# A change to a kernel

A Trainium2 kernel in Tile for eight cores. Each change is traced through the code before it is run; then its result is given, and at the end why.

## The inputs

From the reference program:

~~~python
kernel_name = 'mk_hybrid_d1_jaxref_r8_34913c'
~~~

The reference program's inputs, by name, type and shape, before any split over the cores:

~~~text
L0_attn_a_x: bfloat16 [16, 256, 128]
L0_attn_a_rms_w: bfloat16 [128]
L0_attn_a_in_W: bfloat16 [128, 512]
L0_attn_a_in_b: bfloat16 [512]
L0_attn_a_conv_w: bfloat16 [256, 4]
L0_attn_a_conv_b: bfloat16 [256]
L0_attn_a_A_log: bfloat16 [256, 16]
L0_attn_a_dbc_W: bfloat16 [256, 48]
L0_attn_a_dbc_b: bfloat16 [48]
L0_attn_a_dup_W: bfloat16 [16, 256]
L0_attn_a_dup_b: bfloat16 [256]
L0_attn_a_out_W: bfloat16 [256, 128]
L0_attn_a_out_b: bfloat16 [128]
L0_attn_b_W_in: bfloat16 [512, 128]
L0_attn_b_b_in: bfloat16 [512]
L0_attn_b_W_out: bfloat16 [128, 128]
L0_attn_b_b_out: bfloat16 [128]
L0_ffn_gate_w: bfloat16 [16, 128]
L0_ffn_expert_bias: bfloat16 [16]
L0_ffn_w_gate: bfloat16 [16, 128, 128]
L0_ffn_w_up: bfloat16 [16, 128, 128]
L0_ffn_w_down: bfloat16 [16, 128, 128]
L0_ffn_shared_gate_w: bfloat16 [128, 128]
L0_ffn_shared_up_w: bfloat16 [128, 128]
L0_ffn_shared_down_w: bfloat16 [128, 128]
~~~

## The kernel

This version passes the check below.

~~~python
import numpy as np
import ml_dtypes
import concourse.bass as bass
from concourse import mybir
BF = mybir.dt.bfloat16
F32 = mybir.dt.float32
HF = mybir.dt.float16
ALU = mybir.AluOpType
AF = mybir.ActivationFunctionType
AX = mybir.AxisListType.X
ET = mybir.EngineType
SILU, LNEXP, SQRT = "silu_and_others", "natural_log_exp_and_others", "sqrt_and_others"
def input_shard_spec():
    return {"L0_attn_a_x": (("core_a", "core_b", "hbm"), None, None)}
def kernel(tc, ins, outs):
    nc = tc.nc
    V, S, G, T, Q = nc.vector, nc.scalar, nc.gpsimd, nc.tensor, nc.sync
    bf = ml_dtypes.bfloat16
    NB, NT, E = 2, 256, 16
    x_in = ins["L0_attn_a_x"]
    out = outs[0]
    ident_d = nc.inline_tensor(np.eye(128, dtype=np.float32).astype(bf), name="ident_c")
    cst = tc.sbuf_pool(name="cst", bufs=1)
    wk = tc.sbuf_pool(name="wk", bufs=2)
    one = tc.sbuf_pool(name="one", bufs=1)
    pw = tc.psum_pool(name="pw", bufs=6)
    pa = tc.psum_pool(name="pa", bufs=2)
    with cst as cst, wk as wk, one as one, pw as pw, pa as pa, \
            tc.manual_schedule(engines={ET.Activation, ET.SP, ET.DVE, ET.Pool, ET.PE}), \
            nc.allow_low_precision("bf16 operands, fp32 accumulation"), \
            nc.allow_non_contiguous_dma(reason="small parameter loads"):
        x0s = []
        for b in range(NB):
            x0 = cst.tile([128, 2, 128], BF, name=f"x0_{b}")
            Q.dma_start(out=x0[:], in_=x_in[b, :, :].rearrange("(p c) d -> p c d", c=2))
            x0s.append(x0)
        ident = cst.tile([128, 128], BF, name="ident")
        S.dma_start(out=ident[:], in_=ident_d[:, :])
        inW = cst.tile([128, 512], BF, name="inW")
        S.dma_start(out=inW[:], in_=ins["L0_attn_a_in_W"][:, :])
        cwb = wk.tile([128, 256, 4], BF, name="cwb", tag="hc", bufs=4)
        S.dma_start(out=cwb[:], in_=ins["L0_attn_a_conv_w"][:, :].unsqueeze(0).to_broadcast([128, 256, 4]))
        def col(name, key, n):
            t = cst.tile([128, n], BF, name=name)
            Q.dma_start(out=t[:], in_=ins[key][:].rearrange("(n p) -> p n", p=128))
            return t
        rmsw_b = col("rmsw_b", "L0_attn_a_rms_w", 1)
        inb_b = col("inb_b", "L0_attn_a_in_b", 4)
        cvb_b = col("cvb_b", "L0_attn_a_conv_b", 2)
        cwn_b = cst.tile([128, 2, 4], BF, name="cwn_b")
        G.dma_start(out=cwn_b[:], in_=ins["L0_attn_a_conv_w"][:, :].rearrange("(h p) k -> p h k", p=128))
        dbcW = cst.tile([128, 2, 49], BF, name="dbcW")
        V.memset(dbcW[:], 0.0)
        dsrc = ins["L0_attn_a_dbc_W"][:, :].rearrange("(h p) n -> p h n", p=128)
        S.dma_start(out=dbcW[:, :, 0:16], in_=dsrc[:, :, 0:16])
        S.dma_start(out=dbcW[:, :, 17:49], in_=dsrc[:, :, 16:48])
        dbcb = cst.tile([49, 1], BF, name="dbcb")
        V.memset(dbcb[:], 1.0)
        Q.dma_start(out=dbcb[0:16, :], in_=ins["L0_attn_a_dbc_b"][0:16].rearrange("(n o) -> n o", o=1))
        Q.dma_start(out=dbcb[17:49, :], in_=ins["L0_attn_a_dbc_b"][16:48].rearrange("(n o) -> n o", o=1))
        dupW = cst.tile([17, 256], BF, name="dupW")
        S.dma_start(out=dupW[0:16, :], in_=ins["L0_attn_a_dup_W"][:, :])
        S.dma_start(out=dupW[16:17, :], in_=ins["L0_attn_a_dup_b"][:].rearrange("(o n) -> o n", o=1))
        alog = cst.tile([128, 2, 16], BF, name="alog")
        Q.dma_start(out=alog[:], in_=ins["L0_attn_a_A_log"][:, :].rearrange("(h p) n -> p h n", p=128))
        def bcrow(name, key, n, eng=Q):
            t = cst.tile([128, n], BF, name=name)
            eng.dma_start(out=t[:], in_=ins[key][:].unsqueeze(0).to_broadcast([128, n]))
            return t
        outb = bcrow("outb", "L0_attn_a_out_b", 128, S)
        outW = cst.tile([128, 2, 128], BF, name="outW")
        mhalf = cst.tile([128, 4], F32, name="mhalf")
        G.memset(mhalf[:], -0.5)
        ones1 = cst.tile([1, 128], BF, name="ones1")
        identh = cst.tile([128, 128], HF, name="identh")
        rmsw = cst.tile([128, 1], F32, name="rmsw")
        Wc = cst.tile([128, 4, 256], HF, name="Wc")
        inb = cst.tile([128, 4], F32, name="inb")
        cwn = cst.tile([128, 2, 4], F32, name="cwn")
        corr = cst.tile([128, 2, 3], F32, name="corr")
        x1b = cst.tile([128, 2], F32, name="x1b")
        dbcbf = cst.tile([49, 1], F32, name="dbcbf")
        negA = cst.tile([128, 2, 16], F32, name="negA")
        WT = {nm: cst.tile([128, 17, 128], BF, name=nm + "_T") for nm in ("w_gate", "w_up", "w_down")}
        WinT = cst.tile([128, 512], BF, name="WinT")
        WoT = cst.tile([128, 128], BF, name="WoT")
        gwT = cst.tile([128, 16], BF, name="gwT")
        eb2 = cst.tile([128, 16], F32, name="eb2")
        bin_r = cst.tile([1, 512], BF, name="bin_r")
        late = {}
        def late_loads():
            Q.dma_start(out=outW[:], in_=ins["L0_attn_a_out_W"][:, :].rearrange("(h p) n -> p h n", p=128))
            late["ebias"] = bcrow("ebias", "L0_ffn_expert_bias", 16)
            late["bout"] = bcrow("bout", "L0_attn_b_b_out", 128)
            Q.dma_start(out=bin_r[:], in_=ins["L0_attn_b_b_in"][:].rearrange("(o n) -> o n", o=1))
            Q.dma_start_transpose(out=gwT[:], in_=ins["L0_ffn_gate_w"][:, :])
            for nm in ("w_gate", "w_up", "w_down"):
                Q.dma_start_transpose(out=WT[nm][:, 16, :], in_=ins["L0_ffn_shared_" + nm[2:] + "_w"][:, :])
                Q.dma_start_transpose(out=WT[nm][:, 0:16, :].rearrange("d e i -> d (e i)"),
                                      in_=ins["L0_ffn_" + nm][:, :, :].rearrange("e i d -> (e i) d"))
            Q.dma_start_transpose(out=WinT[:], in_=ins["L0_attn_b_W_in"][:, :])
            Q.dma_start_transpose(out=WoT[:], in_=ins["L0_attn_b_W_out"][:, :])
        AF_ = cst.tile([128, 2, 2 * 16 * 32 + 2], BF, name="AQK")
        AQ = AF_[:, 0, 2:1026].rearrange("p (c h r) -> p c h r", c=2, h=16)
        AK = AF_[:, 1, 0:1024].rearrange("p (c h r) -> p c h r", c=2, h=16)
        Vgs = [cst.tile([128, 2, 16, 9], BF, name=f"Vg{b}") for b in range(NB)]
        class Ev:
            t = None
            def set(self, dt=0.0):
                self.t = now[0] + dt
        now = [0.0]
        free = {"V": 0.0, "A": 0.0, "P": 0.0, "T": 0.0}
        table = [None]
        streams = []
        def use_table(nm):
            if nm and table[0] != nm:
                S.preload_act_table_set(nm)
                table[0] = nm
        slots = {"bx": [0.0] * 3, "hc": [0.0] * 4, "adec": [0.0] * 6, "dist": [0.0] * 4}
        def piece(eng, dur, delay=0.0, ev=(), tab=None, need=None, pe=0.0, pr=None, shy=0.0):
            durs = dur if isinstance(dur, tuple) else (dur,)
            return (eng, durs, delay, tuple(ev), tab, need, pe, pr, shy)
        def release(nm):
            slots[nm].append(now[0])
        def fork(gen, prio, t=None):
            st = [prio, gen, now[0] if t is None else t, None]
            st[3] = next(gen, None)
            if st[3] is not None:
                streams.append(st)
        def streams_prio(prio):
            cur[0][0] = prio
        cur = [None]
        def pump():
            while streams:
                best = None
                for st in streams:
                    eng, durs, delay, evs, tab, need, pe, pr, shy = st[3]
                    if any(e.t is None for e in evs) or (need and not slots[need]):
                        continue
                    ready = max([st[2]] + [e.t for e in evs]) + delay
                    if need:
                        ready = max(ready, min(slots[need]))
                    pend = 0.0
                    if pe:
                        pend = max(ready, free["T"]) + pe
                        ready = max(ready, pend + 0.06)
                    opts = []
                    for e, d in zip(eng, durs):
                        b = max(ready, free[e])
                        sw = 0.0
                        if e == "A" and tab and table[0] != tab:
                            b = max(ready, free[e] + 1.3)
                            sw = 1.3
                        opts.append((b + d + (shy if e == "A" else 0.0), b, e, sw, b + d))
                    _, b, e, sw, end = min(opts)
                    if pr == 0 and sw:
                        continue
                    pr = st[0] if pr is None else pr
                    hold = ((1.0 if e == "A" else 0.5) * (end - b) + sw) * (pr - 1) if e != "T" else 0.7 * (pr - 1)
                    key = (round(b + hold, 2), pr, end)
                    if best is None or key < best[0]:
                        best = (key, st, b, end, e, pend)
                if best is None:
                    raise RuntimeError("no stream can go on")
                _, st, b, end, e, pend = best
                if st[3][5]:
                    slots[st[3][5]].remove(min(slots[st[3][5]]))
                if e == "A":
                    use_table(st[3][4])
                free[e] = end
                if pend:
                    free["T"] = pend
                now[0] = end
                st[2] = pend or end
                cur[0] = st
                try:
                    st[3] = st[1].send(e)
                except StopIteration:
                    streams.remove(st)
        def late_memsets():
            G.memset(ones1[:], 1.0)
            G.memset(AF_[:], 0.0)
            G.memset(AQ[:, :, :, 10:12], 1.0)
            G.memset(AK[:, :, :, 8:10], 0.25)
            for b in range(NB):
                G.memset(Vgs[b][:], 1.0)
        def ln_stats(x, nm, rows):
            st = wk.tile([128, 2, 6], F32, name="st" + nm)
            mv = wk.tile([128, 2, 2], F32, name="mv" + nm)
            for c in range(2):
                V.bn_stats(out=st[:, c, :], in_=x[:, c, :])
            for c in range(2):
                V.bn_aggr(out=mv[:, c, :], in_=st[:, c, :])
            n = len(rows)
            ve = wk.tile([128, 2, n], F32, name="ve" + nm)
            for i, (mu, ad) in enumerate(rows):
                V.tensor_scalar(out=ve[:, :, i:i + 1], in0=mv[:, :, 1:2], scalar1=mu, scalar2=ad, op0=ALU.mult, op1=ALU.add)
            rs = wk.tile([128, 2, n], F32, name="rs" + nm)
            G.tensor_tensor(out=rs[:].rearrange("p c n -> p (c n)"), in0=ve[:].rearrange("p c n -> p (c n)"),
                            in1=mhalf[:, 0:2 * n], op=ALU.pow)
            return mv, rs
        def normed(x, mv, rs, i, nm, dt=HF):
            t = wk.tile([128, 2, 128], dt, name=nm, bufs=1 if dt == F32 else 2)
            eng = G if dt == F32 else V
            for c in range(2):
                eng.tensor_scalar(out=t[:, c, :], in0=x[:, c, :], scalar1=mv[:, c, 0:1], scalar2=rs[:, c, i:i + 1],
                                op0=ALU.subtract, op1=ALU.mult)
            return t
        def transp2(src, nm):
            ps = pw.tile([128, 2, 128], HF, name="tps" + nm, tag="w")
            for c in range(2):
                T.transpose(out=ps[:, c, :], in_=src[:, c, :], identity=identh[:])
            return ps
        def pre_stats(b):
            x0 = x0s[b]
            e1, e2 = 1e-5, 1e-6
            mv, rs = ln_stats(x0, "A", [(1.0, e1), (1.0 + e2, e1 * e2)])
            hT = wk.tile([128, 3 + NT], HF, name="hT")
            V.memset(hT[:, 0:3], 0.0)
            return dict(b=b, x0=x0, mv=mv, rs=rs, hT=hT)
        def pre_h(m):
            h = normed(m["x0"], m["mv"], m["rs"], 1, "hA")
            m["tp"] = transp2(h, "A")
        def pre_hT(m):
            V.tensor_scalar(out=m["hT"][:, 3:].rearrange("m (p c) -> m c p", c=2), in0=m["tp"][:], scalar1=rmsw[:], scalar2=None, op0=ALU.mult)
        def wc(k):
            V.tensor_tensor(out=Wc[:, k, :], in0=inW[:, 0:256], in1=cwb[:, :, k], op=ALU.mult)
        def consts():
            G.tensor_copy(out=inb[:], in_=inb_b[:])
            G.tensor_tensor(out=cwn[:], in0=cwn_b[:], in1=inb[:, 0:2].unsqueeze(2).to_broadcast([128, 2, 4]), op=ALU.mult)
            G.tensor_copy(out=corr[:, :, 2:3], in_=cwn[:, :, 0:1])
            G.tensor_tensor(out=corr[:, :, 1:2], in0=corr[:, :, 2:3], in1=cwn[:, :, 1:2], op=ALU.add)
            G.tensor_tensor(out=corr[:, :, 0:1], in0=corr[:, :, 1:2], in1=cwn[:, :, 2:3], op=ALU.add)
            G.tensor_tensor(out=x1b[:].unsqueeze(2), in0=corr[:, :, 0:1], in1=cwn[:, :, 3:4], op=ALU.add)
            G.tensor_tensor(out=x1b[:], in0=x1b[:], in1=cvb_b[:], op=ALU.add)
            G.tensor_copy(out=dbcbf[:], in_=dbcb[:])
        def pre_px(m, hf):
            hT = m["hT"]
            if hf == 0:
                m["px"] = pw.tile([128, 2, NT], F32, name="px", tag="w")
            for k in range(4):
                T.matmul(out=m["px"][:, hf, :], lhsT=Wc[:, k, 128 * hf:128 * hf + 128], rhs=hT[:, k:k + NT], start=(k == 0), stop=(k == 3))
        def pre_x1(m):
            px = m["px"]
            for hf in range(2):
                V.tensor_tensor(out=px[:, hf, 0:3], in0=px[:, hf, 0:3], in1=corr[:, hf], op=ALU.subtract)
            pre_silu(m)
        def pre_silu(m):
            px = m["px"]
            x1 = m["x1"] = wk.tile([128, 2, NT], HF, name="x1T")
            for hf in range(2):
                S.activation(out=x1[:, hf, :], in_=px[:, hf, :], func=AF.Silu, bias=x1b[:, hf:hf + 1])
        def pre_dbc(m):
            b, x1 = m["b"], m["x1"]
            pd = pw.tile([49, NT], F32, name="pd", tag="w")
            for hf in range(2):
                T.matmul(out=pd[:], lhsT=dbcW[:, hf, :], rhs=x1[:, hf, :], start=(hf == 0), stop=(hf == 1))
            dbc = wk.tile([49, NT], HF, name="dbcT")
            V.tensor_scalar(out=dbc[:], in0=pd[:], scalar1=dbcbf[:], scalar2=None, op0=ALU.add)
            bcd = nc.dram_tensor(f"bcd{b}", [32, NT], HF)
            Q.dma_start(out=bcd[:, :], in_=dbc[17:49, :])
            m["BC"] = BC = []
            for i in range(2):
                t = wk.tile([128, 16, NT], HF, name=f"bc{i}", tag="bc", bufs=4)
                for z in range(0, 16, 4):
                    Q.dma_start(out=t[:, z:z + 4, :], in_=bcd[16 * i + z:16 * i + z + 4, :].unsqueeze(0).to_broadcast([128, 4, NT]))
                BC.append(t)
            pu = m["pu"] = pw.tile([128, 2, NT], F32, name="pu", tag="w")
            for hf in range(2):
                T.matmul(out=pu[:, hf, :], lhsT=dupW[:, 128 * hf:128 * hf + 128], rhs=dbc[0:17, :], start=True, stop=True)
        def pre_g(m):
            pg = m["pg"] = pw.tile([128, 2, NT], F32, name="pg", tag="w")
            for hf in range(2):
                T.matmul(out=pg[:, hf, :], lhsT=inW[:, 256 + 128 * hf:384 + 128 * hf], rhs=m["hT"][:, 3:], start=True, stop=True)
        def pre_sg(m):
            pg = m["pg"]
            sg = m["sg"] = wk.tile([128, 2, NT], HF, name="sgT")
            for hf in range(2):
                S.activation(out=sg[:, hf, :], in_=pg[:, hf, :], func=AF.Silu, bias=inb[:, 2 + hf:3 + hf])
        def pre_base(m):
            base = m["base"] = wk.tile([128, 2, 128], F32, name="baseA", tag="base", bufs=3)
            xn = normed(m["x0"], m["mv"], m["rs"], 0, "xnA", F32)
            G.tensor_tensor(out=base[:], in0=xn[:], in1=m["x0"][:], op=ALU.add)
            G.tensor_tensor(out=base[:], in0=base[:], in1=outb[:].unsqueeze(1).to_broadcast([128, 2, 128]), op=ALU.add)
        def sp_abs(m):
            m["ab"] = ab = wk.tile([128, 2, NT], F32, name="ab", tag="sq", bufs=1)
            for hf in range(2):
                S.activation(out=ab[:, hf], in_=m["pu"][:, hf], func=AF.Abs)
        def sp_log(m):
            ab = m["ab"]
            for hf in range(2):
                S.activation(out=ab[:, hf], in_=ab[:, hf], func=AF.Exp, scale=-1.0)
            for hf in range(2):
                S.activation(out=ab[:, hf], in_=ab[:, hf], func=AF.Ln, bias=1.0)
        def sp_dl(m):
            pu, ab = m["pu"], m["ab"]
            m["dl"] = dl = pw.tile([128, 2, NT], F32, name="dl", tag="w")
            m["dx"] = dx = wk.tile([128, 2, NT], HF, name="dx")
            for hf in range(2):
                V.scalar_tensor_tensor(out=dl[:, hf], in0=pu[:, hf], scalar=0.0, in1=ab[:, hf], op0=ALU.max, op1=ALU.add)
        def sp_dx(m):
            for hf in range(2):
                V.tensor_tensor(out=m["dx"][:, hf], in0=m["dl"][:, hf], in1=m["x1"][:, hf], op=ALU.mult)
        def mamba_exps(m, pr):
            for g in range(8):
                hf, q = divmod(g, 4)
                yield piece("A", 1.43, 0.1, [m["ev_dl"]], LNEXP, "adec")
                if aring:
                    a = m["a", g] = aring.pop(0)
                else:
                    a = m["a", g] = wk.tile([128, 4, NT], F32, name="adec", bufs=6)
                    G.memset(a[:, :, 0:1], 0.0)
                for n in range(4):
                    S.activation(out=a[:, n, 1:], in_=m["dl"][:, hf, 1:], func=AF.Exp,
                                 scale=negA[:, hf, 4 * q + n:4 * q + n + 1])
                m["ev_x", g].set()
        def mamba_bx(m, g):
            hf, q = divmod(g, 4)
            bx = m["bx", g] = wk.tile([128, 4, NT], HF, name="bx", bufs=3)
            V.tensor_tensor(out=bx[:], in0=m["BC"][0][:, 4 * q:4 * q + 4, :],
                            in1=m["dx"][:, hf, :].unsqueeze(1).to_broadcast([128, 4, NT]), op=ALU.mult)
        def mamba_hc(m, g):
            hf, q = divmod(g, 4)
            yield piece("V" if g == 7 else "P", 0.62 if g == 7 else 2.08, 0.13, (), None, "hc")
            bx = m["bx", g]
            hc = wk.tile([128, 4, NT], HF, name="hc", bufs=4)
            eng = V if g == 7 else G
            eng.tensor_tensor(out=hc[:], in0=bx[:], in1=m["BC"][1][:, 4 * q:4 * q + 4, :], op=ALU.mult)
            release("bx")
            yield piece("T", 0.7, 0.1 if g == 7 else 2.5 if m["b"] and g < 6 else 1.0, [m["ev_acc", g - 1]] if g else [])
            release("hc")
            for n in range(4):
                T.matmul(out=m["py"][:, hf, :], lhsT=identh[:], rhs=hc[:, n, :],
                         start=(q + n == 0), stop=(q == 3 and n == 3))
            m["ev_acc", g].set()
        def mamba(m, pr, ev_out, res):
            for g in range(8):
                for k in ("ev_x", "ev_acc"):
                    m.setdefault((k, g), Ev())
            m["ev_dl"] = Ev()
            fork(mamba_exps(m, pr), pr)
            if m["b"]:
                yield piece("V", 0.07, 0.0)
                V.tensor_tensor(out=m["px"][:, :, 0:3], in0=m["px"][:, :, 0:3], in1=corr[:], op=ALU.subtract)
                yield piece("A", 2.9, 0.1, [m0["ev_x", 3]], SILU)
                pre_silu(m)
                pre_sg(m0)
                pre_sg(m)
                yield piece("T", 0.5, -1.8)
                pre_dbc(m)
                m["ev_bc"].set(8.5)
                yield piece("A", 1.8, 0.5, (), LNEXP)
                sp_abs(m)
                sp_log(m)
                yield piece("V", 1.5)
            sp_dl(m)
            m["ev_dl"].set(-0.6)
            yield piece("V", 0.6)
            sp_dx(m)
            m["py"] = pa.tile([128, 2, NT], F32, name="py", tag="a")
            yg = m["yg"] = wk.tile([128, 2, NT], HF, name="yg")
            yield piece("V", 0.6, 0.0, [m["ev_bc"]], None, "bx")
            mamba_bx(m, 0)
            for g in range(8):
                if g < 7:
                    yield piece("V", 0.6, 0.0, (), None, "bx")
                    mamba_bx(m, g + 1)
                yield piece("V", 2.2, 0.1, [m["ev_x", g]])
                bx = m["bx", g]
                V.tensor_tensor_scan(out=bx[:].rearrange("p n t -> p (n t)"),
                                     data0=m["a", g][:].rearrange("p n t -> p (n t)"),
                                     data1=bx[:].rearrange("p n t -> p (n t)"),
                                     initial=0.0, op0=ALU.mult, op1=ALU.add)
                release("adec")
                fork(mamba_hc(m, g), pr)
                if g == 5:
                    yield piece("V", 0.34, 0.0, [m["ev_acc", 3]])
                    V.tensor_tensor(out=yg[:, 0, :], in0=m["py"][:, 0, :], in1=m["sg"][:, 0, :], op=ALU.mult)
            yield piece("V", 0.34, 0.5, [m["ev_acc", 7]])
            V.tensor_tensor(out=yg[:, 1, :], in0=m["py"][:, 1, :], in1=m["sg"][:, 1, :], op=ALU.mult)
            yield piece("T", 0.4, 0.1)
            po = pw.tile([128, 2, 128], F32, name="po", tag="w")
            for c in range(2):
                for hf in range(2):
                    T.matmul(out=po[:, c, :], lhsT=yg[:, hf, :].rearrange("d (p c) -> d c p", c=2)[:, c, :], rhs=outW[:, hf, :],
                             start=(hf == 0), stop=(hf == 1))
            yield piece("V", 0.34, 0.1)
            x1o = wk.tile([128, 2, 128], F32, name="xres", tag="xr", bufs=4)
            V.tensor_tensor(out=x1o[:], in0=po[:], in1=m["base"][:], op=ALU.add)
            res["x"] = x1o
            ev_out.set()
        def ln_emit(x, nm, rows, res):
            yield piece("V", 0.35 + 0.7, 0.13)
            st = wk.tile([128, 2, 6], F32, name="st" + nm)
            mv = wk.tile([128, 2, 2], F32, name="mv" + nm)
            for c in range(2):
                V.bn_stats(out=st[:, c, :], in_=x[:, c, :])
            for c in range(2):
                V.bn_aggr(out=mv[:, c, :], in_=st[:, c, :])
            n = len(rows)
            ve = wk.tile([128, 2, n], F32, name="ve" + nm)
            for i, (mu, ad) in enumerate(rows):
                V.tensor_scalar(out=ve[:, :, i:i + 1], in0=mv[:, :, 1:2], scalar1=mu, scalar2=ad, op0=ALU.mult, op1=ALU.add)
            yield piece("P", 0.33 + 0.33 * n, 0.1)
            rs = wk.tile([128, 2, n], F32, name="rs" + nm)
            G.tensor_tensor(out=rs[:].rearrange("p c n -> p (c n)"), in0=ve[:].rearrange("p c n -> p (c n)"),
                            in1=mhalf[:, 0:2 * n], op=ALU.pow)
            yield piece("V", 0.52, 0.1)
            xn = normed(x, mv, rs, n - 1, "xn" + nm)
            yield piece("T", 0.22, 0.1)
            ps = transp2(xn, nm)
            yield piece("V", 0.2, 0.1)
            xT = wk.tile([128, 256], HF, name="xT" + nm)
            V.tensor_copy(out=xT[:], in_=ps[:].rearrange("d c p -> d (c p)"))
            res.update(mv=mv, rs=rs, xT=xT)
        groups = [[16]] + [list(range(i, i + 2)) for i in range(0, 16, 2)]
        def ffn_mm(f, kind, w, prev):
            for gi, g in enumerate(groups):
                n = len(g)
                yield piece("T", 0.2 * n, 0.0, [f["ev_cb", 0] if f["late"] and kind == "pu" else f["ev_tanh"]] + ([f[prev, gi - 2]] if gi >= 2 else [])
                            + ([f["ev_pu", gi - 3]] if gi >= 3 and kind == "ph" and f["last"] and not f["late"] else []))
                ps = f[kind, gi] = pw.tile([128, 2, 256], F32, name=kind, tag="w")
                for i, e in enumerate(g):
                    T.matmul(out=ps[:, i, :], lhsT=WT[w][:, e, :], rhs=f["xT"][:], start=True, stop=True)
                f["ev_" + kind, gi].set(0.06)
        def ffn_gate(f, pr):
            sg = f["sg"] = wk.tile([128, 17, 256], HF, name="sgF")
            for gi, g in enumerate(groups):
                n = len(g)
                yield piece("A", 0.05 + 0.214 * n, 0.0, [f["ev_ph", gi]], SILU)
                S.activation(out=sg[:, g[0]:g[0] + n, :], in_=f["ph", gi][:, 0:n, :], func=AF.Silu)
                f["ev_g", gi].set()
            f["ev_gates"].set()
        def ffn_up(f, pr):
            b = f["b"]
            for gi, g in enumerate(groups):
                n = len(g)
                yield piece("V", 0.07 + 0.266 * n, 0.1, [f["ev_g", gi], f["ev_pu", gi]])
                if gi == 0:
                    t = f["t", 4] = wk.tile([128, 1, 256], HF, name="ttS", tag=f"ttS{b}", bufs=1)
                    o = 0
                else:
                    q, o = divmod(g[0], 4)
                    if o == 0:
                        f["t", q] = wk.tile([128, 4, 256], HF, name="ttF", tag=f"ttF{b}", bufs=4)
                    t = f["t", q]
                V.tensor_tensor(out=t[:, o:o + n, :], in0=f["pu", gi][:, 0:n, :], in1=f["sg"][:, g[0]:g[0] + n, :], op=ALU.mult)
                f["ev_u", gi].set()
                if gi == 0:
                    fork(ffn_down(f, 4), pr)
                elif o == 2:
                    fork(ffn_comb(f, q), pr - 0.1)
        def ffn_up_late(f, pr):
            b = f["b"]
            for gi, g in enumerate(groups):
                n = len(g)
                q, o = (4, 0) if gi == 0 else divmod(g[0], 4)
                yield piece("V", 0.07 + 0.266 * n, 0.1, [f["ev_pu", gi]] + ([f["ev_cb", q]] if gi else []))
                if o == 0:
                    f["t", q] = wk.tile([128, 1 if q == 4 else 4, 256], HF, name="ttF",
                                        tag=f"ttS{b}" if q == 4 else f"ttF{b}", bufs=1 if q == 4 else 4)
                t = f["t", q]
                if q == 4:
                    V.tensor_copy(out=t[:], in_=f["pu", gi][:, 0:1, :])
                else:
                    V.tensor_tensor(out=t[:, o:o + n, :], in0=f["pu", gi][:, 0:n, :], in1=f["cB"][:, g[0]:g[0] + n, :], op=ALU.mult)
                f["ev_u", gi].set()
                if q == 4 or o == 2:
                    fork(ffn_sg(f, q), 1.5)
        def ffn_sg(f, q):
            e = yield piece(f["ceng"] if q < 4 else "V", (0.6, 2.1) if q < 4 else 0.2, 0.13,
                            [f["ev_g", 0]] if q == 4 else [f["ev_g", 2 * q + 2]])
            t = f["t", q]
            eng = V if e == "V" else G
            g0, n = (16, 1) if q == 4 else (4 * q, 4)
            eng.tensor_tensor(out=t[:], in0=t[:], in1=f["sg"][:, g0:g0 + n, :], op=ALU.mult)
            yield from ffn_down(f, q)
        def ffn_down(f, q):
            yield piece("T", 0.7 if q < 4 else 0.2, 0.1 if f["nd"] == 4 else 1.0, [f["ev_d0"]] if q < 4 else [])
            if q == 4:
                f["py"] = pa.tile([128, 2, 128], F32, name="pyF", tag="a")
            f["nd"] += 1
            es = [16] if q == 4 else list(range(4 * q, 4 * q + 4))
            for i, e in enumerate(es):
                for c in range(2):
                    T.matmul(out=f["py"][:, c, :], lhsT=f["t", q][:, i, 128 * c:128 * c + 128], rhs=WT["w_down"][:, e, :],
                             start=(q == 4 and c == 0), stop=(f["nd"] == 5 and i == 3), skip_group_check=True)
            if q == 4:
                f["ev_d0"].set()
            if f["nd"] == 5:
                f["ev_d"].set()
        def ffn_comb(f, q):
            e = yield piece(f["ceng"], (0.6, 2.1)[:len(f["ceng"])], 0.13, [f["ev_cb", q]])
            t = f["t", q]
            eng = V if e == "V" else G
            eng.tensor_tensor(out=t[:], in0=t[:], in1=f["cB"][:, 4 * q:4 * q + 4, :], op=ALU.mult)
            yield from ffn_down(f, q)
        def ffn(x, b, li, last, pr, ev_out, res, ev_gate=None, ceng="V"):
            f = dict(b=b, ev_tanh=Ev(), ev_d0=Ev(), ev_d=Ev(), nd=0, ceng=ceng, last=last, late=ev_gate is not None, ev_gates=Ev() if last else res["ev_gates"])
            for gi in range(len(groups)):
                for k in ("ev_g", "ev_ph", "ev_pu", "ev_u"):
                    f[k, gi] = Ev()
            for q in range(4):
                f["ev_cb", q] = Ev()
            yield from ln_emit(x, "F", [(1.0, 1e-5)], f)
            xT = f["xT"]
            yield piece("T", 0.05, 0.1)
            pgt = pw.tile([128, 2, 16], F32, name="pgt", tag="w")
            for c in range(2):
                T.matmul(out=pgt[:, c, :], lhsT=xT[:, 128 * c:128 * c + 128], rhs=gwT[:], start=True, stop=True)
            yield piece("A", 0.1, 0.1, (), LNEXP if ev_gate else SILU, pr=0 if ev_gate else None)
            sc = wk.tile([128, 2, 16], F32, name="sc")
            if ev_gate:
                S.activation(out=sc[:], in_=pgt[:], func=AF.Exp, scale=-1.0)
                f["ev_tanh"] = ev_gate
            else:
                S.activation(out=sc[:], in_=pgt[:], func=AF.Tanh, scale=0.5)
                f["ev_tanh"].set()
            fork(ffn_mm(f, "ph", "w_gate", "ev_g"), 1 if ev_gate else pr)
            fork(ffn_mm(f, "pu", "w_up", "ev_u"), 1.5 if ev_gate else pr + 0.05)
            fork(ffn_gate(f, pr), 1 if ev_gate else pr)
            fork(ffn_up_late(f, pr) if ev_gate else ffn_up(f, pr), 1.5 if ev_gate else pr + 0.05)
            yield piece("V", 1.85, 0.15)
            if ev_gate:
                V.tensor_scalar(out=sc[:], in0=sc[:], scalar1=1.0, scalar2=None, op0=ALU.add)
                V.reciprocal(out=sc[:], in_=sc[:])
                V.tensor_scalar(out=sc[:], in0=sc[:], scalar1=2.0, scalar2=-1.0, op0=ALU.mult, op1=ALU.add)
            sel = wk.tile([128, 2, 16], F32, name="sel")
            V.tensor_tensor(out=sel[:], in0=sc[:], in1=eb2[:].unsqueeze(1).to_broadcast([128, 2, 16]), op=ALU.add)
            m8 = wk.tile([128, 2, 8], F32, name="m8")
            rep = wk.tile([128, 2, 16], F32, name="rep")
            V.tensor_scalar(out=sc[:], in0=sc[:], scalar1=1.0, scalar2=1e-9, op0=ALU.add, op1=ALU.max)
            for c in range(2):
                V.max(out=m8[:, c, :], in_=sel[:, c, :])
            for c in range(2):
                V.match_replace(out=rep[:, c, :], in_to_replace=m8[:, c, :], in_values=sel[:, c, :], imm_value=-3e38)
            V.scalar_tensor_tensor(out=sc[:], in0=rep[:], scalar=-1e38, in1=sc[:], op0=ALU.is_lt, op1=ALU.mult)
            sm = wk.tile([128, 2], F32, name="sm")
            V.reduce_sum(out=sm[:], in_=sc[:], axis=AX)
            V.reciprocal(out=sm[:], in_=sm[:])
            cb = wk.tile([128, 2, 16], HF, name="cb")
            V.scalar_tensor_tensor(out=cb[:], in0=sc[:], scalar=2.826, in1=sm[:].unsqueeze(2).to_broadcast([128, 2, 16]),
                                   op0=ALU.mult, op1=ALU.mult)
            yield piece("T", 0.22, 0.1)
            pc = pw.tile([16, 256], HF, name="pc", tag="w")
            for c in range(2):
                T.transpose(out=pc[:, 128 * c:128 * c + 128], in_=cb[:, c, :], identity=identh[:])
            yield piece("V", 0.2, 0.1)
            cT = wk.tile([16, 256], HF, name="cT")
            V.tensor_copy(out=cT[:], in_=pc[:])
            cd = nc.dram_tensor(f"cd{b}_{li}", [16, 256], HF)
            Q.dma_start(out=cd[:, :], in_=cT[:])
            cB = f["cB"] = wk.tile([128, 16, 256], HF, name="cB", tag="bc", bufs=4)
            for z in range(4):
                Q.dma_start(out=cB[:, 4 * z:4 * z + 4, :], in_=cd[4 * z:4 * z + 4, :].unsqueeze(0).to_broadcast([128, 4, 256]))
                f["ev_cb", z].set(5.4 + 0.8 * z)
            yield piece("V", 0.34, 0.1, [f["ev_d"]], pr=1.3 if f["late"] else 1)
            xo = wk.tile([128, 2, 128], BF if last else F32, name="xfin" if last else "xres2", tag="xfin" if last else "xr", bufs=2 if last else 4)
            V.tensor_tensor(out=xo[:], in0=f["py"][:], in1=x[:], op=ALU.add)
            res["x"] = xo
            ev_out.set()
        def attn_base(m, x):
            yield piece("P", 2.9, 0.0)
            X = normed(x, m["mv"], m["rs"], 0, "XB", F32)
            base = m["base"] = wk.tile([128, 2, 128], F32, name="baseB", tag="base", bufs=3)
            G.tensor_tensor(out=base[:], in0=X[:], in1=x[:], op=ALU.add)
            G.tensor_tensor(out=base[:], in0=base[:], in1=late["bout"][:].unsqueeze(1).to_broadcast([128, 2, 128]), op=ALU.add)
            m["ev_base"].set()
        def attn_bias(m):
            yield piece("T", 0.8, 0.5)
            m["pps"] = []
            for c in range(2):
                pp = pw.tile([128, 512], F32, name="pp", tag="w")
                T.matmul(out=pp[:], lhsT=ones1[:], rhs=bin_r[:], start=True, stop=False)
                m["pps"].append(pp)
            m["ev_pp"].set()
        def attn_vg(m, P4s, b):
            Vg = m["Vg"] = Vgs[b]
            Gt = m["Gt"] = wk.tile([128, 2, 16, 8], HF, name="Gt")
            for c in range(2):
                for dst, r in ((Vg[:, c, :, 0:8], 2), (Gt[:, c, :, :], 3)):
                    e = yield piece("AV", (0.17, 0.2), 0.0, shy=m["shy"])
                    if e == "A":
                        S.copy(out=dst, in_=P4s[c][:, :, r, :])
                    else:
                        V.tensor_copy(out=dst, in_=P4s[c][:, :, r, :])
        def attn_clamp(m):
            AT = m["AT"]
            for g in range(4):
                for j in range(4):
                    e = yield piece("AV", (0.48, 0.6), 0.0, [m["ev_AT"], m["ev_go"]], None, None if j else "dist", 0.36,
                                    shy=m["shy_c"](g))
                    if j == 0:
                        d = m["ds"][g] = wk.tile([128, 4, 2, 256], BF, name="dist", bufs=4)
                    ph = pw.tile([128, 2, 256], F32, name="psq", tag="w")
                    for kc in range(2):
                        T.matmul(out=ph[:, kc, :], lhsT=AT[1][32 * j:32 * j + 12, g, 128 * kc:128 * kc + 128],
                                 rhs=AT[0][32 * j:32 * j + 12, g, :], start=True, stop=True)
                    if e == "A":
                        S.activation(out=d[:, j, :, :], in_=ph[:], func=AF.Relu)
                    else:
                        V.tensor_scalar(out=d[:, j, :, :], in0=ph[:], scalar1=0.0, scalar2=None, op0=ALU.max)
                m["ev_c", g].set(0.2)
        def attn_av(m, g):
            yield piece("T", 0.5, 0.1)
            d, Vg = m["ds"][g], m["Vg"]
            for hd in range(4 * g, 4 * g + 4):
                for qc in range(2):
                    for kc in range(2):
                        T.matmul(out=m["pav"][:, qc, hd, :], lhsT=d[:, hd % 4, kc, 128 * qc:128 * qc + 128], rhs=Vg[:, kc, hd, :],
                                 start=(hd + qc + kc == 0), stop=(kc == 1), skip_group_check=True)
            release("dist")
            if g == 3:
                m["ev_av"].set()
        def attn(x, b, pr, ev_out, res, ev_sqrt, ev_lnexp, shy, shy_c):
            e1 = 1e-5
            m = dict(shy=shy, shy_c=shy_c, ev_AT=Ev(), ev_go=Ev(), ev_av=Ev(), ev_base=Ev(), ev_pp=Ev(), ds={})
            for g in range(4):
                m["ev_c", g] = Ev()
            fork(attn_bias(m), pr)
            yield from ln_emit(x, "B", [(1.0, e1), (1.0 + e1, e1 * e1)], m)
            xT = m["xT"]
            fork(attn_base(m, x), pr + 0.5)
            P4s = []
            yield piece("T", 0.8, 0.1, [m["ev_pp"]])
            for c in range(2):
                T.matmul(out=m["pps"][c][:], lhsT=xT[:, 128 * c:128 * c + 128], rhs=WinT[:], start=False, stop=True)
                P4s.append(m["pps"][c][:].rearrange("t (h r i) -> t h r i", h=16, r=4))
            for c in range(2):
                for i, (A_, sc_) in enumerate(((AQ, -2.0), (AK, 1.0))):
                    e = yield piece("AV", (0.17, 0.2), 0.1 if c + i == 0 else 0.0, shy=m["shy"])
                    if e == "A":
                        S.activation(out=A_[:, c, :, 0:8], in_=P4s[c][:, :, i, :], func=AF.Copy, scale=sc_)
                    else:
                        V.tensor_scalar(out=A_[:, c, :, 0:8], in0=P4s[c][:, :, i, :], scalar1=sc_, scalar2=None, op0=ALU.mult)
            fork(attn_vg(m, P4s, b), pr + 0.3)
            sq = wk.tile([128, 2, 32, 8], F32, name="sq", tag="sq", bufs=1)
            for i, A_ in enumerate((AQ, AK)):
                e = yield piece("AV", (0.31, 0.34), 0.0, shy=m["shy"])
                o = sq[:, i].rearrange("p (c h) r -> p c h r", c=2)
                if e == "A":
                    S.activation(out=o, in_=A_[:, :, :, 0:8], func=AF.Square)
                else:
                    V.tensor_tensor(out=o, in0=A_[:, :, :, 0:8], in1=A_[:, :, :, 0:8], op=ALU.mult)
            yield piece("V", 1.2, 0.1)
            s2 = wk.tile([128, 2, 32], F32, name="s2")
            V.reduce_sum(out=s2[:], in_=sq[:], axis=AX)
            hi = AF_[:, :, 0:1024].rearrange("p s (g r) -> p s g r", r=32)
            V.tensor_copy(out=hi[:, :, :, 10], in_=s2[:])
            V.tensor_tensor(out=hi[:, :, :, 11], in0=s2[:], in1=hi[:, :, :, 10], op=ALU.subtract)
            yield piece("T", 1.6, 0.1)
            pss = []
            for i, A_ in enumerate((AQ, AK)):
                ps = pw.tile([128, 4, 256], BF, name="psT", tag="w")
                for g in range(4):
                    for c in range(2):
                        T.transpose(out=ps[:, g, 128 * c:128 * c + 128],
                                    in_=A_[:, c, 4 * g:4 * g + 4, :].rearrange("p h r -> p (h r)"), identity=ident[:])
                pss.append(ps)
            AT = m["AT"] = []
            for i in range(2):
                e = yield piece("AV", (0.9, 0.6), 0.1 if i == 0 else -0.6, shy=m["shy"])
                t = wk.tile([128, 4, 256], BF, name=f"AT{i}", bufs=2)
                if e == "A":
                    S.copy(out=t[:], in_=pss[i][:])
                else:
                    V.tensor_copy(out=t[:], in_=pss[i][:])
                AT.append(t)
            m["ev_AT"].set(0.3)
            m["ev_go"].set()
            fork(attn_clamp(m), pr)
            for g in range(4):
                yield piece("A", 1.8, 0.1, [m["ev_c", g], ev_sqrt], SQRT, pr=1)
                S.activation(out=m["ds"][g][:], in_=m["ds"][g][:], func=AF.Sqrt)
            m["pav"] = pa.tile([128, 2, 16, 9], F32, name="pav", tag="a")
            for g0 in (0, 2):
                ls = []
                for g in (g0, g0 + 1):
                    yield piece("A", 1.8, 0.0, [ev_lnexp], LNEXP, pr=1)
                    l = wk.tile([128, 4, 2, 256], HF, name="lw")
                    S.activation(out=l[:], in_=m["ds"][g][:], func=AF.Ln, bias=1e-4)
                    ls.append(l)
                for g in (g0, g0 + 1):
                    yield piece("A", 1.8, 0.0, (), LNEXP, pr=1)
                    S.activation(out=m["ds"][g][:], in_=ls[g - g0][:], func=AF.Exp, scale=-2.0)
                    fork(attn_av(m, g), pr)
            res["ev_act"].set()
            yield piece("V", 1.5, 0.1, [m["ev_av"]])
            Gt, pav = m["Gt"], m["pav"]
            rd = wk.tile([128, 2, 16], F32, name="rd")
            V.tensor_scalar(out=rd[:], in0=pav[:, :, :, 8], scalar1=1e-4, scalar2=None, op0=ALU.add)
            V.reciprocal(out=rd[:], in_=rd[:])
            gr = wk.tile([128, 2, 16, 8], F32, name="gr", bufs=1)
            V.tensor_tensor(out=gr[:], in0=Gt[:], in1=rd[:].unsqueeze(3).to_broadcast([128, 2, 16, 8]), op=ALU.mult)
            O = wk.tile([128, 2, 16, 8], HF, name="O")
            V.tensor_tensor(out=O[:], in0=pav[:, :, :, 0:8], in1=gr[:], op=ALU.mult)
            yield piece("T", 0.22, 0.1)
            ps = pw.tile([128, 2, 128], HF, name="tpsO", tag="w")
            for c in range(2):
                T.transpose(out=ps[:, c, :], in_=O[:, c].rearrange("p h i -> p (h i)"), identity=identh[:])
            yield piece("V", 0.2, 0.1)
            OT = wk.tile([128, 2, 128], HF, name="OT")
            V.tensor_copy(out=OT[:], in_=ps[:])
            yield piece("T", 0.22, 0.1)
            po = pw.tile([128, 2, 128], F32, name="poB", tag="w")
            for c in range(2):
                T.matmul(out=po[:, c, :], lhsT=OT[:, c, :], rhs=WoT[:], start=True, stop=True)
            yield piece("V", 0.34, 0.1, [m["ev_base"]])
            xo = wk.tile([128, 2, 128], F32, name="xres3", tag="xr", bufs=4)
            V.tensor_tensor(out=xo[:], in0=po[:], in1=m["base"][:], op=ALU.add)
            res["x"] = xo
            ev_out.set()
        def gather(x, b):
            every = wk.tile([128, 8, 256], BF, name=f"every{b}", tag="adec", bufs=6)
            with tc.collective(replica_groups=[list(range(8))], shared_outs=[every[:]], sems=1) as cc:
                (recv,) = cc.sems
                cc.remote_dma_broadcast_einops(every[:], x[:].rearrange("p c d -> p (c d)"), remote_sem=recv, repeat="R p f -> S p R f")
                cc.wait_inc(recv, 16, acquire=[every[:]])
            o = out[:, :, :].rearrange("(r b) (p c) d -> b p r (c d)", b=2, c=2)
            Q.dma_start(out=o[b], in_=every[:])
        use_table(SILU)
        m0 = pre_stats(0)
        m1 = pre_stats(1)
        V.tensor_copy(out=identh[:], in_=ident[:])
        consts()
        aring = [wk.tile([128, 4, NT], F32, name="adec", bufs=6) for _ in range(6)]
        for a in aring:
            G.memset(a[:, :, 0:1], 0.0)
        late_memsets()
        pre_h(m0)
        V.tensor_copy(out=rmsw[:], in_=rmsw_b[:])
        wc(0)
        wc(1)
        pre_hT(m0)
        wc(2)
        wc(3)
        pre_px(m0, 0)
        pre_px(m0, 1)
        pre_x1(m0)
        use_table(LNEXP)
        S.activation(out=negA[:], in_=alog[:], func=AF.Exp)
        pre_h(m1)
        pre_dbc(m0)
        pre_hT(m1)
        sp_abs(m0)
        V.tensor_scalar(out=negA[:], in0=negA[:], scalar1=-1.0, scalar2=None, op0=ALU.mult)
        sp_log(m0)
        pre_px(m1, 0)
        pre_px(m1, 1)
        pre_g(m0)
        pre_g(m1)
        pre_base(m0)
        pre_base(m1)
        late_loads()
        m0["ev_bc"], m1["ev_bc"] = Ev(), Ev()
        m0["ev_bc"].t = 0.0
        m1["ev_x", 7] = Ev()
        free["P"] = 2.0
        R = [dict(ev_act=Ev(), ev_gates=Ev()), dict(ev_act=Ev(), ev_gates=Ev())]
        done = Ev()
        done.t = 0.0
        evs = {k: Ev() for k in ("m0", "m1", "f00", "f10", "a0", "a1", "f01", "f11")}
        def batch0():
            yield from mamba(m0, 1, evs["m0"], R[0])
            V.tensor_scalar(out=eb2[:], in0=late["ebias"][:], scalar1=2.0, scalar2=None, op0=ALU.mult)
            yield from ffn(R[0]["x"], 0, 0, False, 1, evs["f00"], R[0])
            streams_prio(2)
            yield from attn(R[0]["x"], 0, 2, evs["a0"], R[0], m1["ev_x", 7], R[1]["ev_gates"], -2.0, lambda g: -2.0)
            streams_prio(3)
            yield from ffn(R[0]["x"], 0, 1, True, 3, evs["f01"], R[0], R[1]["ev_act"], "V")
            yield piece("P", 3.5)
            gather(R[0]["x"], 0)
        def batch1():
            yield from mamba(m1, 2, evs["m1"], R[1])
            streams_prio(1)
            yield from ffn(R[1]["x"], 1, 0, False, 1, evs["f10"], R[1])
            yield from attn(R[1]["x"], 1, 1, evs["a1"], R[1], R[0]["ev_act"], done, 0.8, lambda g: 0.0 if R[0]["ev_act"].t is not None and g == 0 else 1.5)
            yield from ffn(R[1]["x"], 1, 1, True, 1, evs["f11"], R[1])
            yield piece("P", 3.5, 0.0, [evs["f01"]])
            gather(R[1]["x"], 1)
        fork(batch0(), 1, 0.0)
        fork(batch1(), 2, 0.0)
        pump()
~~~

## The check

Each version is built for the chip and then run in the instruction-level simulator with its race detector on. The run must end, and the outputs must be finite and agree with the reference within bounds. A version can fail by a data race, a semaphore race, a deadlock, NaN or inf, wrong values, a read of memory that it has not written, or a refusal by the build. The simulator fills memory that was never written with NaN and refuses most reads of bytes that still belong to an earlier tile. Tile gives a tile its slot at its first write; tiles of one tag take their slots in the order in which the code first writes them, while other ready work may be reordered; a deadlock over slots is found when the kernel is built.

## Change 1, to the kernel above

~~~diff
--- before.py
+++ after.py
@@ -240,11 +240,10 @@
                 m["px"] = pw.tile([128, 2, NT], F32, name="px", tag="w")
             for k in range(4):
                 T.matmul(out=m["px"][:, hf, :], lhsT=Wc[:, k, 128 * hf:128 * hf + 128], rhs=hT[:, k:k + NT], start=(k == 0), stop=(k == 3))
-        def pre_x1(m):
+        def pre_x1(m, hf):
             px = m["px"]
-            for hf in range(2):
-                V.tensor_tensor(out=px[:, hf, 0:3], in0=px[:, hf, 0:3], in1=corr[:, hf], op=ALU.subtract)
-            pre_silu(m)
+            V.tensor_tensor(out=px[:, hf, 0:3], in0=px[:, hf, 0:3], in1=corr[:, hf], op=ALU.subtract)
+            S.activation(out=m["x1"][:, hf, :], in_=px[:, hf, :], func=AF.Silu, bias=x1b[:, hf:hf + 1])
         def pre_silu(m):
             px = m["px"]
             x1 = m["x1"] = wk.tile([128, 2, NT], HF, name="x1T")
@@ -259,15 +258,22 @@
             V.tensor_scalar(out=dbc[:], in0=pd[:], scalar1=dbcbf[:], scalar2=None, op0=ALU.add)
             bcd = nc.dram_tensor(f"bcd{b}", [32, NT], HF)
             Q.dma_start(out=bcd[:, :], in_=dbc[17:49, :])
-            m["BC"] = BC = []
-            for i in range(2):
-                t = wk.tile([128, 16, NT], HF, name=f"bc{i}", tag="bc", bufs=4)
-                for z in range(0, 16, 4):
-                    Q.dma_start(out=t[:, z:z + 4, :], in_=bcd[16 * i + z:16 * i + z + 4, :].unsqueeze(0).to_broadcast([128, 4, NT]))
-                BC.append(t)
+            m["BC"] = BC = [wk.tile([128, 16, NT], HF, name=f"bc{i}", tag="bc", bufs=4) for i in range(2)]
+            first = [(0, 4), (1, 0), (0, 8), (1, 4), (0, 12), (1, 8), (1, 12), (0, 0)] if b == 0 else \
+                [(i, z) for i in range(2) for z in range(0, 16, 4)]
+            for i, z in first:
+                Q.dma_start(out=BC[i][:, z:z + 4, :], in_=bcd[16 * i + z:16 * i + z + 4, :].unsqueeze(0).to_broadcast([128, 4, NT]))
             pu = m["pu"] = pw.tile([128, 2, NT], F32, name="pu", tag="w")
             for hf in range(2):
                 T.matmul(out=pu[:, hf, :], lhsT=dupW[:, 128 * hf:128 * hf + 128], rhs=dbc[0:17, :], start=True, stop=True)
+            if b == 0:
+                m["pB"] = []
+                for z in range(2):
+                    pB = pw.tile([128, 2, NT], F32, name="pB", tag="w")
+                    for n in range(2):
+                        T.matmul(out=pB[:, n, :], lhsT=identh[0:49, 17 + 2 * z + n:18 + 2 * z + n].to_broadcast([49, 128]),
+                                 rhs=dbc[:], start=True, stop=True)
+                    m["pB"].append(pB)
         def pre_g(m):
             pg = m["pg"] = pw.tile([128, 2, NT], F32, name="pg", tag="w")
             for hf in range(2):
@@ -317,6 +323,11 @@
         def mamba_bx(m, g):
             hf, q = divmod(g, 4)
             bx = m["bx", g] = wk.tile([128, 4, NT], HF, name="bx", bufs=3)
+            if g == 0 and m["b"] == 0:
+                for z in range(2):
+                    V.tensor_tensor(out=bx[:, 2 * z:2 * z + 2, :], in0=m["pB"][z][:],
+                                    in1=m["dx"][:, hf, :].unsqueeze(1).to_broadcast([128, 2, NT]), op=ALU.mult)
+                return
             V.tensor_tensor(out=bx[:], in0=m["BC"][0][:, 4 * q:4 * q + 4, :],
                             in1=m["dx"][:, hf, :].unsqueeze(1).to_broadcast([128, 4, NT]), op=ALU.mult)
         def mamba_hc(m, g):
@@ -355,7 +366,7 @@
                 yield piece("V", 1.5)
             sp_dl(m)
             m["ev_dl"].set(-0.6)
-            yield piece("V", 0.6)
+            yield piece("V", 0.6, 0.3)
             sp_dx(m)
             m["py"] = pa.tile([128, 2, NT], F32, name="py", tag="a")
             yg = m["yg"] = wk.tile([128, 2, NT], HF, name="yg")
@@ -734,9 +745,10 @@
         pre_hT(m0)
         wc(2)
         wc(3)
-        pre_px(m0, 0)
-        pre_px(m0, 1)
-        pre_x1(m0)
+        m0["x1"] = wk.tile([128, 2, NT], HF, name="x1T")
+        for hf in range(2):
+            pre_px(m0, hf)
+            pre_x1(m0, hf)
         use_table(LNEXP)
         S.activation(out=negA[:], in_=alog[:], func=AF.Exp)
         pre_h(m1)
~~~

### Trace

1. The hunks in order.
- `pre_x1(m, hf)`: per half, a VectorE subtract in place on `px[:, hf, 0:3]`, then a Silu into `m["x1"][:, hf, :]`. It no longer calls `pre_silu`.
- `pre_dbc`: both `bc` tiles are created up front, and for b == 0 the eight broadcast loads take the order of `first`.
- `pre_dbc`, b == 0: two new PSUM tiles `pB` in pool `pw`, tag "w", filled by four matmuls with `identh[0:49, 17+2z+n : 18+2z+n].to_broadcast([49, 128])` and `rhs=dbc[:]`.
- `mamba_bx`: for g == 0 of batch 0, `bx` is built from `pB[0]` and `pB[1]` and not from `BC[0]`.
- `mamba`: one piece gets delay 0.3.
- Top level: `m0["x1"]` is created, then `pre_px` and `pre_x1` alternate over hf.

2. `pre_x1`. Is `m["x1"]` there, and is every byte written before `pre_dbc(m0)` reads it? `m0["x1"] = wk.tile([128, 2, NT], HF, name="x1T")` precedes the loop, and hf = 0, 1 write both halves. The name "x1T" matches the one in `pre_silu`, which m1 still calls. m0 no longer calls `pre_silu`, and nothing else relied on that call. Closed.

3. The `px` bank under alternation. `px` is 2·256·4 = 2048 bytes, so both halves share one bank. The trip hf = 1 issues a `start` matmul while VectorE and ScalarE may be touching half 0. Can that collide? Tile orders accesses of two engines to one bank of a tensor. The Trainium skill's PSUM page says that the first matmul of a group clears has-written bits over the whole bank and leaves the data. Half 0's group has already ended with `stop=(k == 3)`, so its data stays. Closed.

4. The `first` list for b == 0: i = 0 takes z = 4, 8, 12, 0 and i = 1 takes z = 0, 4, 8, 12. All eight chunks are present. The first writes come as `bc0` then `bc1`, the creation order. For b == 1 the old order is rebuilt. Closed.

5. The selector matmul. Column 17+2z+n of the identity, repeated 128 times, has its single one at row 17+2z+n, so every output partition gets `dbc` row 17+2z+n. `bcd` takes rows 17 to 48, so row 17 is `bcd` row 0, and z, n in {0, 1} give rows 17 to 20, which are B's states 0 to 3. That is what `BC[0][:, 0:4, :]` holds. Both operands start at partition 0 with 49 partitions, both are HF, and the output is 256 fp32 columns per half. `identh` is written by `V.tensor_copy(out=identh[:], in_=ident[:])` beforehand. The second `start` in the bank clears bits only, and nothing accumulates. Is the repeated column legal as a stationary operand? The Trainium skill does not forbid a step of zero along the free dimension. No failure is shown by these lines.

6. `mamba_bx` for g = 0. `in0` is PSUM and `in1` is `dx` in SBUF: one PSUM input on VectorE, SBUF output. The two trips cover `bx` 0:2 and 2:4. Values are right.

7. Slots of tag "w". `pw` has `bufs=6`, and each slot is a bank. With `pa` at 2, all eight banks are used. First writes in code order, with the last reader of each:
- tps m0: read by `pre_hT(m0)`, over early.
- px m0: read by the Silu in `pre_x1`, over early.
- tps m1: read by `pre_hT(m1)`, which is emitted after `pre_dbc(m0)`.
- pd m0: read by the `dbc` tensor_scalar.
- pu m0: read by `sp_abs(m0)` and finally by `sp_dl(m0)`.
- pB0, pB1: read by `mamba_bx(m0, 0)`.
- px m1: from `pre_px(m1, 0)`, read finally by `pre_silu(m1)`.
- pg m0 and pg m1: from `pre_g`, read by `pre_sg(m0)` and `pre_sg(m1)`.
- dl m0: from `sp_dl(m0)`.

8. Peak during the preamble. At pB1 the candidates are tps m1, pd, pu, pB0, pB1, with px m0 already consumed: five. After `pre_hT(m1)` and the `dbc` write, tps m1 and pd end. Then pu, pB0, pB1, px m1, pg m0, pg m1 come to exactly six. All of them can be written, so `pre_g(m1)` passes.

9. The next first write is `dl`. Can any of the six be free by then? `fork(batch0(), 1, 0.0)` calls `next(gen)`. That runs `mamba(m0, ...)`; `m["b"]` is 0, so the `if m["b"]` block is skipped and `sp_dl(m)` is emitted before the first yield of the stream. `batch1` has not even been forked. Its first instruction is `V.scalar_tensor_tensor(out=dl[:, hf], in0=pu[:, hf], ...)`, which needs a seventh slot.
- pu: its last readers are the two `sp_dl` instructions, which write `dl`. It cannot end before `dl` has a slot.
- pB0 and pB1: their only reader is `mamba_bx(m0, 0)`, which takes `in1=m["dx"]`. `dx` is written by `sp_dx` from `m["dl"]`. They cannot end before `dl` is written.
- px m1: its last reader is `pre_silu(m1)`, yielded after `[m0["ev_x", 3]]`, which is set in `mamba_exps` once the exponentials of group 3 are emitted. Those read `m["dl"]` and stand earlier on ScalarE.
- pg m0 and pg m1: `pre_sg(m0)` and `pre_sg(m1)` are emitted right after that `pre_silu(m1)`, behind the same exponentials.
Every holder waits for `dl`, and `dl` waits for a holder.

10. Could reordering rescue it? Tiles of one tag are first written in code order, so `dl` cannot precede px m1, pg m0 or pg m1. Even with those three aside, engine order is fixed for all five engines by `manual_schedule`, and the ScalarE Silus sit behind exponentials that need `dl`. Before the change the live set was pu, px m1, pg m0, pg m1, so `dl` was the fifth of six. The two `pB` tiles turn four into six.

11. The delay hunk: `piece("V", 0.6, 0.3)` only moves model times in `pump`. It comes after `sp_dl` has been emitted and changes no slot. Closed.

12. Ranking. Values, loads and bank sharing hold. The slot cycle at `dl` of batch 0 is certain on every schedule and is met while Tile assigns slots, before any run. The forecast is a deadlock over tag "w", found when the kernel is built.

Verdict before the run: it deadlocks (chance of passing: 3 in 100).

### Result

The version deadlocked.

~~~text
concourse.bass_interp.DeadlockException: Deadlock detected!
Tile dl_332 (needed by I-334, InstTensorScalarPtr from kernel.py::306) is waiting for a slot of tag 'w' of pool 'pw' (bufs=6); all of that tag's slots are held by pB_275, pB_278, pg_299, pg_302, pu_272, px_290.
If the tiles on a line above must be live at the same time, raise bufs= for their tag or give some of them another tag.
Core 0, ins I-335, InstTensorScalarPtr from kernel.py::306 deadlocked waiting for instruction I-334, InstTensorScalarPtr from kernel.py::306 to complete in instruction I-335
Core 0, ins I-336, InstTensorTensor from kernel.py::355 deadlocked waiting for instruction I-335, InstTensorScalarPtr from kernel.py::306 to start in instruction I-336
Core 0, ins I-337, InstActivation from kernel.py::320 deadlocked waiting for instruction I-335, InstTensorScalarPtr from kernel.py::306 to complete in instruction I-337
Core 0, ins I-337, InstActivation from kernel.py::320 deadlocked waiting for instruction I-334, InstTensorScalarPtr from kernel.py::306 to complete in instruction I-337
Core 0, ins I-338, InstActivation from kernel.py::320 deadlocked waiting for instruction I-337, InstActivation from kernel.py::320 to start in instruction I-338
Core 0, ins I-339, InstActivation from kernels/tile_own_
~~~

## Trying a fix

Step 9 found it: `dl_332`, needed by I-334 in `sp_dl`, is the seventh claimant of the six slots, held by `pu_272`, `pB_275`, `pB_278`, `px_290`, `pg_299`, `pg_302`. The repair moves both `pB` tiles to pool `pa`, idle until `py`.

~~~diff
--- before.py
+++ after.py
@@ -270,5 +270,5 @@
                 m["pB"] = []
                 for z in range(2):
-                    pB = pw.tile([128, 2, NT], F32, name="pB", tag="w")
+                    pB = pa.tile([128, 2, NT], F32, name="pB", tag="a")
                     for n in range(2):
                         T.matmul(out=pB[:, n, :], lhsT=identh[0:49, 17 + 2 * z + n:18 + 2 * z + n].to_broadcast([49, 128]),
~~~

Tag "w" returns to `pu`, `px` and two `pg` when `dl` comes, so `dl` is the fifth of six. The two `pB` tiles fill tag "a" until `mamba_bx(m0, 0)`. The first write of `py` reads `hc`, made from that `bx`, so it can wait for them without a cycle. Each tile is one bank, so the total stays eight. What remains is the zero-step stationary operand and a piece order shifted by the 0.3 delay; both look harmless. Chance of passing: 88 in 100.

The patched version passed the check.

The run confirms that with both `pB` tiles in `pa` the build ends and the values hold; the patched version was not run on a chip. The patch cures the fault. By the code it gives up no overlap: each batch's `py` already stands behind `mamba_bx(m0, 0)`. By the count, emitting `pre_g(m1)` after batch 0's `sp_dl` would also free a slot for `dl`. No hunk was tested alone.

## Why change 1 failed

The rule that decides the case is that a tile needs a free slot of its tag at its first write, and when all slots are held, at least one holder's last use must be able to run without the new tile, or no slot ever comes free. It comes from the stated check and the message. Before the change four tiles of tag "w" were live when `dl` of batch 0 came, so two slots were spare and that write had one.

On a chip. The build stops while the instructions are being ordered, so no program exists and nothing reaches a chip.

The trace in hindsight. The forecast was right. Steps 7 to 9 decided it. Two statements are wrong as worded. The first is step 9's "`batch1` has not even been forked. Its first instruction is `V.scalar_tensor_tensor(out=dl[:, hf]". If "Its" means `batch1`, that stream begins with the `px` subtraction; the quoted write belongs to `batch0`, whose `m["b"]` is 0. The cycle does not depend on it. The second is step 11's claim that the delay only moves model times and changes no slot: `pump` picks the next stream and the engine by those times, so the delay can change the order of later instructions and of later first writes in tag "w". Batch 0's first `dl` is already emitted by then, so the verdict stands. Step 5's repeated column as stationary operand was left open; the patched version keeps those matmuls, and the build and simulator accept them. The patched version also keeps the alternating `px` halves of step 3 and the 0.3 delay.

To carry over. When a change adds tiles to a shared PSUM tag and their reader needs a result that itself takes a slot of that tag, count the tiles live at that result's first write, including ones whose readers stand behind it in engine order, against `bufs`.
